# A change to a kernel

A Trainium2 kernel in raw Bass. Each change is traced through the code before it is run; then its result is given, and at the end why.

## The inputs

From the reference program:

~~~python
kernel_name = 'mk_seq_preln_d2_jaxref_r8_de47d8'
~~~

The reference program's inputs, by name, type and shape:

~~~text
L0_attn_x: float32 [32, 256, 128]
L0_attn_Wa: float32 [128, 128]
L0_attn_Wx: float32 [128, 128]
L0_attn_ba: float32 [128]
L0_attn_bx: float32 [128]
L0_attn_Lam: float32 [128]
L0_ffn_router_w: float32 [128, 14]
L0_ffn_w1: float32 [14, 128, 256]
L0_ffn_b1: float32 [14, 256]
L0_ffn_w2: float32 [14, 256, 128]
L0_ffn_b2: float32 [14, 128]
L1_attn_in_proj_w: float32 [800, 128]
L1_attn_conv_w: float32 [512, 1, 4]
L1_attn_conv_b: float32 [512]
L1_attn_dt_bias: float32 [32]
L1_attn_A_log: float32 [32]
L1_attn_D: float32 [32]
L1_attn_norm_w: float32 [256]
L1_attn_out_proj_w: float32 [128, 256]
L1_ffn_norm_scale: float32 [128]
L1_ffn_gate_w: float32 [128, 8]
L1_ffn_gate_b: float32 [8]
L1_ffn_mlp1_w: float32 [8, 128, 512]
L1_ffn_mlp1_b: float32 [8, 512]
L1_ffn_mlp2_w: float32 [8, 256, 128]
L1_ffn_mlp2_b: float32 [8, 128]
~~~

## The kernel

This version passes the check below. Parts that the changes do not touch are left out, as marked.

~~~python
from contextlib import ExitStack
import concourse.bass as bass
from concourse import mybir
F32 = mybir.dt.float32
BF16 = mybir.dt.bfloat16
I32 = mybir.dt.int32
ALU = mybir.AluOpType
ACT = mybir.ActivationFunctionType
AX = mybir.AxisListType
P = 128
D = 128
SEQ = 256
NB = 32
NT = NB * SEQ // P
# ... lines 15 to 17 left out
E1, F1, H1 = 8, 512, 256
NJ0 = -(-(NT + E0) // 4) * 4
NJ1 = -(-(2 * NT + E1) // 4) * 4
NH, HD, ST, DI = 32, 8, 128, 256
Q = 64
NC = SEQ // Q
# ... lines 24 to 63 left out
def setup(nc, m, d):
    with ExitStack() as ctx:
# ... lines 66 to 74 left out
        def _(e):
# ... lines 76 to 80 left out
            dm(m.Gw[:], d.L1_ffn_gate_w)
# ... lines 82 to 85 left out
            dm(m.hv[0:NH, 0:1], col(d.L1_attn_dt_bias))
            dm(m.hv[0:NH, 1:2], col(d.L1_attn_A_log))
# ... lines 88 to 92 left out
            dm(m.Dh[:], d.L1_attn_D.rearrange("(o h) -> o h", o=1).broadcast_to([P, NH]))
            dm(m.gb[:], d.L1_ffn_gate_b.rearrange("(o h) -> o h", o=1).broadcast_to([P, E1]))
# ... lines 95 to 102 left out
        def _(e):
# ... lines 104 to 116 left out
            for b in range(2):
                c(e.memset(m.rh[:, b, :], 0.0))
                for r in range(3):
                    v = m.rh[32 * r:32 * r + 32, b, :].rearrange("p (h l) -> p h l", l=Q)
                    c(e.affine_select(out=v, in_=v, compare_op=ALU.not_equal, fill=-1.0, base=0,
                                      pattern=[[-1, NH], [0, Q]], channel_multiplier=1))
# ... lines 123 to 148 left out
        def _(e):
# ... lines 150 to 155 left out
            c(e.activation(m.hv[0:NH, 2:3], m.hv[0:NH, 1:2], ACT.Exp))
            c(e.mul(m.hv[0:NH, 3:4], m.hv[0:NH, 2:3], -1.0))
# ... lines 158 to 167 left out
        def _(e):
# ... lines 169 to 171 left out
            for k in range(7):
                n = 32 if k == 6 else P
                c(e.tensor_copy(m.WinT[:, k * 128:k * 128 + n], pT[:, k // 4, (k % 4) * 128:(k % 4) * 128 + n]))
# ... lines 175 to 177 left out
            c(e.tensor_scalar(m.Gw[:], m.Gw[:], m.vec[:, 3:4], None, ALU.mult))
def rglru(nc, m, d):
    W = TPS * P
    with ExitStack() as ctx:
# ... lines 182 to 185 left out
        xnT, hT = sb("xnT", [P, 4, W]), sb("hT", [P, 2, W])
# ... lines 187 to 192 left out
        (s_mva, s_xn, s_xT, s_xnT, s_gates, s_tr, s_ti, s_ex, s_at, s_sq, s_rt, s_gi, s_y, s_yT, s_x1, s_mvb, s_hn,
         s_hT, s_hTs, s_log, s_lgd, s_hst0, s_hst1, c_st, c_rs, c_rs2, c_bt) = (sem(n) for n in
            ("mva", "xn", "xT", "xnT", "gates", "tr", "ti", "ex", "at", "sq", "rt", "gi", "y", "yT", "x1", "mvb",
             "hn", "hT", "hTs", "log", "lgd", "hst0", "hst1", "cst", "crs", "crs2", "cbt"))
# ... lines 197 to 200 left out
        def _(e):
            def pre(j, b, q):
# ... lines 203 to 205 left out
                for t in range(TPS):
                    e.bn_stats(sta[:, b, t, :], m.X[:, bass.ds(j * TPS + t, 1), :].rearrange("p c d -> p (c d)")).then_inc(c_st, 1)
# ... lines 208 to 211 left out
            def norm(j, b, mv, rs, out, chain, done):
                e.wait_ge(chain, j * 2 + 2)
                for t in range(TPS):
                    e.tensor_scalar(out[:, b, t, :], m.X[:, bass.ds(j * TPS + t, 1), :].rearrange("p c d -> p (c d)"),
# ... lines 216 to 225 left out
            def decay(j, b, q):
                e.wait_ge(s_ex, j + 1)
                e.tensor_scalar(at[:, b, :], ex[:, b, :], m.vec[:, 4:5], 1.0, ALU.mult, ALU.min).then_inc(s_at, 1)
                e.wait_ge(s_at, j + 1)
                e.tensor_tensor(sq[:, b, :], at[:, b, :], at[:, b, :], ALU.mult).then_inc(s_sq, 1)
                e.wait_ge(s_ti, j + 1)
                e.scalar_tensor_tensor(out=gi[:, b, :], in0=ti[:, b, :], scalar=1.0, in1=xnT[:, b, :],
                                       op0=ALU.add, op1=ALU.mult).then_inc(s_gi, 1)
            def scan(j, b, q):
# ... lines 235 to 238 left out
                for g in range(2):
                    v = slice(g * SEQ, (g + 1) * SEQ)
                    ins = e.tensor_tensor_scan(yf[:, b, v], at[:, b, v], bt[:, b, v], 0.0, ALU.mult, ALU.add)
                ins.then_inc(s_y, 1)
            def post(j, b, q):
                e.wait_ge(s_yT, j + 1)
                x = m.X[:, bass.ds(j * TPS, TPS), :].rearrange("p c d -> p (c d)")
# ... lines 246 to 248 left out
                for t in range(TPS):
                    e.bn_stats(stb[:, b, t, :], m.X[:, bass.ds(j * TPS + t, 1), :].rearrange("p c d -> p (c d)")).then_inc(c_rs2, 1)
# ... lines 251 to 254 left out
            def logits(j, b, q):
                e.wait_ge(s_log, j + 1)
                e.tensor_copy(m.lg0[:, bass.ds(j * TPS, TPS), :],
                              pL[:, 0:TPS * E0].rearrange("p (t k) -> p t k", k=E0)).then_inc(s_lgd, 1)
            pipeline(e, NS1, [(3, post), (2, scan), (0, pre), (1, decay), (3, post_norm), (0, pre_norm), (4, logits)])
# ... lines 260 to 273 left out
        def _(e):
            for b in range(2):
                e.dma_start(m.junk[0:1, b:b + 1], d.x[0:1, b:b + 1]).then_inc(s_hst[b], 16)
            def store(j, b, q):
                e.wait_ge(s_hn, j * TPS + TPS)
                e.dma_start(m.h0[bass.ds(j * W, W), :].rearrange("(c p) f -> p c f", p=P), hn[:, b]).then_inc(s_hst[b], 16)
# ... lines 280 to 283 left out
        def _(e):
# ... lines 285 to 312 left out
            def logits(j, b, q):
# ... lines 314 to 316 left out
                for t in range(TPS):
                    ins = e.matmul(pL[:, t * E0:(t + 1) * E0], hT[:, b, t * P:(t + 1) * P], m.Wr[:], start=True, stop=True)
# ... lines 319 to 321 left out
        def _(e):
# ... lines 323 to 327 left out
            def tanhs(j, b, q):
                e.wait_ge(s_gates, j + 1)
                e.activation(tr[:, b, :], pR[:], ACT.Tanh, bias=m.vec[:, 5:6], scale=0.5).then_inc(s_tr, 1)
                e.activation(ti[:, b, :], pI[:], ACT.Tanh, bias=m.vec[:, 6:7], scale=0.5).then_inc(s_ti, 1)
                e.wait_ge(s_tr, j + 1)
                e.activation(ex[:, b, :], tr[:, b, :], ACT.Exp, bias=m.cst[:, 0:1], scale=-0.5 * LN8).then_inc(s_ex, 1)
            def root(j, b, q):
                e.wait_ge(s_sq, j + 1)
                e.activation(rt[:, b, :], sq[:, b, :], ACT.Sqrt, bias=m.cst[:, 1:2], scale=-0.25).then_inc(s_rt, 1)
            def ht(j, b, q):
                e.wait_ge(s_hT, j + 1)
                e.copy(hT[:, b, :], pH[:]).then_inc(s_hTs, 1)
            pipeline(e, NS1, [(2, root), (1, tanhs), (4, ht), (0, xnt)])
def route(nc, m, d, layer):
    E, K, NJ = ((E0, 1, NJ0), (E1, 2, NJ1))[layer]
    lg = (m.lg0, m.lg1)[layer]
    with ExitStack() as ctx:
# ... lines 345 to 365 left out
        lgv = lg[:].rearrange("p t k -> p k t")
# ... lines 367 to 369 left out
        def _(e):
# ... lines 371 to 438 left out
            for k in range(K):
                base = k * NT
                def match(j, b, q, k=k, base=base):
                    if not (k == 0 and isinstance(j, int) and j < 2):
                        e.wait_ge(s_used, j + (base - 1))
                    lan = lanef[:, k, bass.ds(j, 1)]
                    tl = tilf[:, k, bass.ds(j, 1)]
                    e.tensor_scalar(mb[:, b, :], m.ioc[:, 0:P], lan, None, ALU.is_equal).then_inc(s_m, 1)
                    e.tensor_scalar(ma[:, b, :], m.ioc[:, 0:NJ], tl, m.idp1[:, bass.ds(j, 1)],
# ... lines 448 to 482 left out
def experts(nc, m, d, layer):
    E, NJ, F = ((E0, NJ0, F0), (E1, NJ1, F1))[layer]
# ... lines 485 to 488 left out
    with ExitStack() as ctx:
# ... lines 490 to 492 left out
        ix, xs, xT = sb("ix", 1, I32), sb("xs", D), sb("xT", D)
        hb, hh, hT = sb("hb", F), sb("hh", 256), sb("hT", 256)
# ... lines 495 to 497 left out
        s_xTp, s_xT, s_h, s_hb, s_hh, s_hTp, s_hT, s_y, s_yo, s_gm, s_sg, s_ln, s_gl, s_ix = (
            sem(n) for n in ("xTp", "xT", "h", "hb", "hh", "hTp", "hT", "y", "yo", "gm", "sg", "ln", "gl", "ix"))
# ... lines 500 to 503 left out
        def expert_registers(e):
            regs = [e.alloc_register(f"expert{layer}_{i}") for i in range(2 * R)]
            def load(turn):
                e.load(regs, ex[0:1, bass.ds(turn * R, 2 * R)])
# ... lines 508 to 512 left out
        def _(e):
            def index(j, b, q):
# ... lines 515 to 517 left out
                e.tensor_copy(ix[:, b, :], src[:, bass.ds(j, 1)]).then_inc(s_ix, 1)
            def gather(j, b, q):
# ... lines 520 to 523 left out
                e.indirect_dma_start(xs[:, b, :], None, hd, bass.IndirectOffsetOnAxis(ap=ix[:, b, :], axis=0)).then_inc(s_gat[b], 16)
# ... lines 525 to 532 left out
        def _(e):
            load_experts, expert = expert_registers(e)
            def turn_x(j, b, q):
# ... lines 536 to 538 left out
                e.transpose(pX[:, b % 2, 0:P], xs[:, b, :], m.ident[:]).then_inc(s_xTp, 1)
            def up(j, b, q):
# ... lines 541 to 544 left out
                e.matmul(pH[:, b % 2, 0:F], xT[:, b, :], w1[:, bass.ds(r, 1), :].rearrange("p o f -> p (o f)"), start=True, stop=True).then_inc(s_h, 1)
# ... lines 546 to 552 left out
            def down(j, b, q):
# ... lines 554 to 557 left out
                for c in range(2):
                    ins = e.matmul(pY[:, b % 2, 0:P], hT[:, b, c * P:(c + 1) * P],
                                   w2[:, bass.ds(r * 2 + c, 1), :].rearrange("p o f -> p (o f)"), start=c == 0, stop=c == 1)
# ... lines 561 to 563 left out
        def _(e):
# ... lines 565 to 569 left out
            def act(j, b, q):
# ... lines 571 to 575 left out
                else:
# ... lines 577 to 579 left out
                    e.activation(sg[:, b, :], g[:, b, :], ACT.Sigmoid, scale=1.702).then_inc(s_sg, 1)
            def ht(j, b, q):
# ... lines 582 to 584 left out
                e.copy(hT[:, b, :], pT[:, b % 2, 0:256]).then_inc(s_hT, 1)
            pipeline(e, NJ, [(7, ht), (3, xt), (5, act)], R)
        @block.vector
        def _(e):
            load_experts, expert = expert_registers(e)
            def bias1(j, b, q):
# ... lines 591 to 595 left out
                e.tensor_tensor(hb[:, b, :], pH[:, b % 2, 0:F], b1[:, bass.ds(r, 1), :].rearrange("p o f -> p (o f)"), ALU.add).then_inc(s_hb, 1)
            def clip(j, b, q):
                hv = hb[:, b, :].rearrange("p (f two) -> p f two", two=2)
# ... lines 599 to 601 left out
                e.tensor_scalar(g[:, b, :], hv[:, :, 0], 7.0, None, ALU.min).then_inc(s_gm, 1)
                e.tensor_scalar(ln[:, b, :], hv[:, :, 1], 7.0, -7.0, ALU.min, ALU.max).then_inc(s_ln, 1)
# ... lines 604 to 608 left out
            def bias2(j, b, q):
# ... lines 610 to 613 left out
                e.tensor_tensor(yo[:, b, :], pY[:, b % 2, 0:P], b2[:, bass.ds(r, 1), :].rearrange("p o f -> p (o f)"), ALU.add).then_inc(s_yo, 1)
            pipeline(e, NJ, [(DOWN, bias2)] + [(5, glu)] * layer + [(UP, bias1)] + [(UP, clip)] * layer, R, load_experts)
        @block.sync
        def _(e):
            def store(j, b, q):
                e.wait_ge(s_yo, j + 1)
                e.dma_start(ys[bass.ds(j * P, P), :], yo[:, b, :]).then_inc(s_sto[b], 16)
# ... lines 621 to 623 left out
def mamba(nc, m, d):
    with ExitStack() as ctx:
        sb = lambda n, s, t=F32: ctx.enter_context(nc.sbuf_tensor("m_" + n, s, t))
        sem = lambda n: m.sem("m_" + n)
        yg, un, uT = sb("yg", [P, 2, 2, D]), sb("un", [P, 2, 2, D]), sb("uT", [P, 2, SEQ])
        sta, mva, rsa = sb("sta", [P, 2, 2, 6]), sb("mva", [P, 2, 2, 2]), sb("rsa", [P, 2, 2, 2])
        stc, mvc, rsc = sb("stc", [P, 2, 2, 6]), sb("mvc", [P, 2, 2, 2]), sb("rsc", [P, 2, 6, 2])
        acc, xc = sb("acc", [P, 4, SEQ]), sb("xc", [P, 4, SEQ])
        dtr, dab, dln, dmx = (sb(n, [NH, SEQ]) for n in ("dtr", "dab", "dln", "dmx"))
        dt, dA, acs = sb("dt", [NH, 2, SEQ]), sb("dA", [NH, SEQ]), sb("acs", [NH, 2, SEQ])
        nr, r2 = sb("nr", [NH, SEQ]), sb("r2", [NH, 2 * Q])
        p1, p2, pm = sb("p1", [NH, SEQ]), sb("p2", [NH, SEQ]), sb("pm", [NH, SEQ], BF16)
        ew, dtt = sb("ew", [P, 2, 2, 4, NH]), sb("dtt", [P, 2, 2, NH])
        xs, xd, sz = (sb(n, [P, 2, 2, DI]) for n in ("xs", "xd", "sz"))
        xdt = sb("xdt", [P, 2, DI])
        cbs, cbm = sb("cbs", [P, 2, 384]), sb("cbm", [P, 2, 2, Q])
        x1, x23, x3b = sb("x1", [Q, 2, DI]), sb("x23", [P, 2, 2, DI]), sb("x3b", [Q, 2, DI])
        E, M = sb("E", [P, 2, 512]), sb("M", [P, 4, 512])
        t1, y, gt, gT = sb("t1", [P, 2, DI]), sb("y", [P, 2, DI]), sb("gt", [P, 2, 2, DI]), sb("gT", [P, 512])
        ss, rr = sb("ss", [P, 2, 2]), sb("rr", [P, 2, 2, 2])
        h1, hT = sb("h1", [P, 2, 2, D]), sb("hT", [P, SEQ])
        done_with = m.lg0[:].rearrange("p t k -> p (t k)")
        v = done_with[:, 0:4 * D].rearrange("p (b t f) -> p b t f", b=2, t=2)
        sqj = done_with[:, 4 * D:4 * D + DI]
        bank = [ctx.enter_context(nc.psum_tensor(f"m_b{k}", [P, 512], F32)) for k in range(4)]
        pArg = ctx.enter_context(nc.psum_tensor("m_arg", [P, 2, 512], F32))
        pD = ctx.enter_context(nc.psum_tensor("m_D", [P, 2, 512], F32))
        k = {n: sem(n) for n in (
            "x2", "mva", "cst", "rs", "un", "uT_p", "uT", "conv_p", "dt_p", "z_p", "xp", "acc0", "acc", "xc", "sz",
            "dtr", "dtc", "sp", "dtv", "hmv", "hm", "acs", "p", "q", "lp", "rows", "argd", "arg", "E", "M", "D", "O",
            "t1", "xd0", "xd", "Y", "gt", "ss", "rr", "gT_p", "gT", "out", "x3", "mvc", "cst3", "rs3", "v", "h1",
            "hT_p", "hT", "gate", "lg", "x4", "hm_p", "ew", "xT_p", "cb_p", "xs", "cbs", "xdt", "xm", "xoff", "x23",
# ... lines 656 to 671 stand in the diff
                i = place - back
                other, name = uses[i % len(uses)]
                jj = j + (lag - other) + i // len(uses)
                if isinstance(j, int):
                    if jj < 0:
                        if i // len(uses) < -8:
                            return
                        continue
                    if jj >= NB:
                        continue
                e.wait_ge(k[name], jj + 1)
                return
        def tiles(j, n=2):
            return m.X[:, bass.ds(j * 2, n), :]
        row = lambda a: a.rearrange("p c d -> p (c d)")
        @block.sync
        def _(e):
            e.dma_start(m.w1b, d.L1_ffn_mlp1_w.rearrange("e p f -> p e f")).then_inc(k["w"], 16)
            e.dma_start(m.b1b, d.L1_ffn_mlp1_b.rearrange("(o e) f -> o e f", o=1).broadcast_to([P, E1, F1])).then_inc(k["w"], 16)
            e.dma_start(m.w2b, d.L1_ffn_mlp2_w.rearrange("e (c p) f -> p (e c) f", p=P)).then_inc(k["w"], 16)
            e.dma_start(m.b2b, d.L1_ffn_mlp2_b.rearrange("(o e) f -> o e f", o=1).broadcast_to([P, E1, D])).then_inc(k["w"], 16)
# ... lines 693 to 701 left out
                    for c in range(2):
                        o = t * 128 + c * Q
                        e.dma_start(m.rh[96 + 3 * c:99 + 3 * c, t, :].rearrange("r (h l) -> r h l", l=Q),
                                    m.lp[0:96, b, o:o + Q]).then_inc(k[f"rows{t}"], 16)
                return piece
            def store(j, b, q):
                e.wait_ge(k["h1"], j * 2 + 2)
                e.dma_start(m.h1d[bass.ds(j * SEQ, SEQ), :].rearrange("(c p) f -> p c f", p=P), h1[:, b]).then_inc(s_st[b], 16)
            pipeline(e, NB, timeline([(43.5, store), (21.5, rows(0)), (24.5, rows(1))]))
            e.wait_ge(k["w"], 64)
            for b in range(2):
                e.wait_ge(s_st[b], 16 * (NB // 2 + 1))
        @block.tensor
# ... lines 715 to 725 stand in the diff
                    ins.then_inc(k["conv_p"], 1)
# ... lines 727 to 733 stand in the diff
            def exponents(u):
                def piece(j, b, q):
                    t = u // 4
                    if u % 4 == 0:
                        e.wait_ge(k[f"rows{t}"], j * 32 + 32)
                    if not (early(j, 1) and u < 2):
                        e.wait_ge(k["E"], j * 8 + (u - 1))
                    e.matmul(pArg[:, u % 2, :], m.lp[0:102, b, t * P:(t + 1) * P],
                             m.rh[0:102, t, (u % 4) * 512:(u % 4 + 1) * 512], start=True, stop=True).then_inc(k["arg"], 1)
                return piece
            def diagonal(u):
                def piece(j, b, q):
                    t = u // 4
                    e.wait_ge(k["M"], j * 8 + (u + 1))
                    if u == 0:
                        e.wait_ge(k["xm"], j * 2 + 2)
                    if u % 4 == 0 and not early(j, 1):
                        e.wait_ge(k["Y"], j * 8 + 4 * (t - 1))
                    for i in range(4):
                        hp = (u % 4) * 4 + i
                        ins = e.matmul(pD[:, t, hp * 32:hp * 32 + 32], M[:, u % 4, i * P:(i + 1) * P],
                                       m.xm[:, b, t, hp * 32:hp * 32 + 32], start=True, stop=True)
                    ins.then_inc(k["D"], 1)
                return piece
            def off_diagonal(j, b, q):
# ... lines 759 to 765 stand in the diff
                e.matmul(O[0:Q, DI:2 * DI], cbs[:, b, P:P + Q], x23[:, b, 0, :], start=True, stop=True)
                e.matmul(O[Q:P, DI:2 * DI], cbs[:, b, P + Q:2 * P], x23[:, b, 1, :], start=True, stop=False, skip_group_check=True)
                e.matmul(O[Q:P, DI:2 * DI], cbs[0:Q, b, 2 * P + Q:3 * P], x3b[:, b, :], start=False, stop=True,
                         skip_group_check=True).then_inc(k["O"], 1)
# ... lines 770 to 807 stand in the diff
                                       m.WoT[:, c, :], start=c == 0, stop=c == 1)
# ... lines 809 to 821 stand in the diff
            pipeline(e, NB, timeline(
# ... lines 823 to 830 stand in the diff
            e.preload_act_table_set("natural_log_exp_and_others")
            def softplus(j, b, q):
# ... lines 833 to 839 stand in the diff
                e.activation(dab[:], dab[:], ACT.Exp, scale=-1.0).then_inc(k["dtc"], 1)
                e.wait_ge(k["dtc"], j * 3 + 2)
                if not early(j, 1):
                    e.wait_ge(k["dtv"], j)
                e.activation(dln[:], dab[:], ACT.Ln, bias=m.cst[0:NH, 2:3], scale=1.0).then_inc(k["dtc"], 1)
            def conv_input(h):
                def piece(j, b, q):
                    if not early(j, 2):
                        e.wait_ge(k["acc"], j * 4 - 4)
                    if not early(j, 1):
                        e.wait_ge(k["xc"], j)
                    e.wait_ge(k["conv_p"], j * 2 + (h + 1))
                    e.copy(m.xp[:, b, 2 * h:2 * h + 2, 3:3 + SEQ], bank[h][:].rearrange("p (c l) -> p c l", c=2)).then_inc(k["xp"], 1)
                    for c in range(2):
                        ch = 2 * h + c
                        ins = e.activation(acc[:, ch, :], bank[h][:, c * SEQ:(c + 1) * SEQ], ACT.Identity,
                                           bias=m.cb[:, ch:ch + 1], scale=m.cw[:, ch, 3:4])
                    ins.then_inc(k[("acc0a", "acc0")[h]], 1)
                return piece
            def part0(j, b, q):
# ... lines 860 to 865 left out
            def part1(j, b, q):
# ... lines 867 to 870 left out
            def part2(j, b, q):
# ... lines 872 to 875 left out
            def keep_uT(j, b, q):
# ... lines 877 to 879 left out
                e.copy(uT[:, b, :], bank[0][:, 0:SEQ]).then_inc(k["uT"], 1)
            def decay(u):
                def piece(j, b, q):
                    e.wait_ge(k["arg"], j * 8 + (u + 1))
                    if not (early(j, 1) and u < 2):
                        e.wait_ge(k["M"], j * 8 + (u - 1))
                    e.activation(E[:, u % 2, :], pArg[:, u % 2, :], ACT.Exp).then_inc(k["E"], 1)
                return piece
            def boundary_decays(j, b, q):
                e.wait_ge(k["hm_p"], j + 1)
                if not early(j, 2):
                    e.wait_ge(k["t1"], j - 1)
# ... lines 892 to 894 left out
                e.activation(ew[:, b].rearrange("p t k h -> p (t k h)"), bank[0][:, 0:2 * P], ACT.Exp)
                e.copy(dtt[:, b].rearrange("p t h -> p (t h)"), bank[0][:, 2 * P:2 * P + 2 * NH]).then_inc(k["ew"], 1)
            def silu(j, b, q):
# ... lines 898 to 904 left out
                e.activation(sz[:, b].rearrange("p t f -> p (t f)"), bank[2][:], ACT.Silu).then_inc(k["sz"], 1)
                e.preload_act_table_set("natural_log_exp_and_others")
            def keep_x(j, b, q):
# ... lines 908 to 911 left out
                e.copy(xs[:, b].rearrange("p t f -> p (t f)"), bank[1][:]).then_inc(k["xs"], 1)
            def keep_bc(j, b, q):
# ... lines 914 to 917 left out
                e.copy(cbs[:, b, :], bank[2][:, 0:384]).then_inc(k["cbs"], 1)
            def spread_x(j, b, q):
# ... lines 920 to 925 left out
            def square_sum(t):
                def piece(j, b, q):
                    e.wait_ge(k["gt"], j * 2 + (t + 1))
                    if not early(j, 2):
                        e.wait_ge(k["rr"], j * 2 - 2)
                    if not (early(j, 1) and t == 0):
                        e.wait_ge(k["ss"], j * 2 + t)
                    e.activation(sqj, gt[:, b, t, :], ACT.Square, accum_out=ss[:, b, t:t + 1]).then_inc(k["ss"], 1)
                return piece
            def keep_gT(j, b, q):
                e.wait_ge(k["gT_p"], j + 1)
                if not early(j, 1):
                    e.wait_ge(k["out"], j)
                e.copy(gT[:], bank[1][:]).then_inc(k["gT"], 1)
            def scale_h(j, b, q):
                e.wait_ge(k["rs3"], j * 6 + 6)
                e.wait_ge(k["v"], j * 2 + 2)
                e.wait_ge(s_st[b], q * 16 + 16)
                if not early(j, 2):
                    e.wait_ge(k["hT_p"], j - 1)
                for t in range(2):
                    e.mul(h1[:, b, t, :], v[:, b, t, :], rsc[:, b, 5, t:t + 1]).then_inc(k["h1"], 1)
            def keep_hT(j, b, q):
                e.wait_ge(k["hT_p"], j + 1)
                if not early(j, 1):
# ... lines 951 to 961 stand in the diff
                if not early(j, 2):
                    e.wait_ge(k["hm_p"], j - 1)
                    e.wait_ge(k["q"], j * 2 - 2)
                e.wait_ge(k["dtr"], j + 1)
                e.tensor_scalar(dmx[:], dtr[:], 0.0, None, ALU.max).then_inc(k["sp"], 1)
                e.wait_ge(k["sp"], j + 1)
                e.wait_ge(k["dtc"], j * 3 + 3)
                e.tensor_tensor(dt[:, b, :], dmx[:], dln[:], ALU.add).then_inc(k["dtv"], 1)
                e.wait_ge(k["dtv"], j + 1)
                e.tensor_scalar(dA[:], dt[:, b, :], m.hv[0:NH, 3:4], None, ALU.mult).then_inc(k["dA"], 1)
                e.wait_ge(k["dA"], j + 1)
                e.tensor_tensor_scan(acs[:, b, :], m.rst[0:NH, :], dA[:], 0.0, ALU.mult, ALU.add).then_inc(k["acs"], 1)
            def boundary_sums(j, b, q):
# ... lines 975 to 978 left out
                c(e.tensor_tensor(nr[:].rearrange("h (c l) -> h c l", l=Q), a[:, :, Q - 1:Q].broadcast_to([NH, NC, Q]), a, ALU.subtract))
# ... lines 980 to 987 left out
            def taps(*steps):
                def piece(j, b, q):
                    for h, tap in steps:
                        for ch in (2 * h, 2 * h + 1):
                            if tap == 0:
                                e.wait_ge(k["xp"], j * 2 + (h + 1))
                                e.wait_ge(k[("acc0a", "acc0")[h]], j + 1)
                            else:
                                e.wait_ge(k["cst"], j * 8 + (4 * h + 2 * (tap - 1) + ch % 2 + 1))
                            ins = e.scalar_tensor_tensor(out=acc[:, ch, :], in0=m.xp[:, b, ch, tap:tap + SEQ],
                                                         scalar=m.cw[:, ch, tap:tap + 1], in1=acc[:, ch, :],
                                                         op0=ALU.mult, op1=ALU.add)
                            ins.then_inc(k["cst"] if tap < 2 else k["acc"], 1)
                return piece
            def add_expert(j, b, q):
                e.wait_ge(k["yg"], j * 32 + 32)
                for t in range(2):
                    x = m.X[:, bass.ds(j * 2 + t, 1), :].rearrange("p c d -> p (c d)")
                    e.scalar_tensor_tensor(out=x, in0=yg[:, b, t, :], scalar=m.wt0[:, bass.ds(j * 2 + t, 1)], in1=x,
# ... lines 1007 to 1011 left out
                for t in range(2):
                    e.bn_stats(sta[:, b, t, :], m.X[:, bass.ds(j * 2 + t, 1), :].rearrange("p c d -> p (c d)")).then_inc(k["mva"], 1)
# ... lines 1014 to 1017 left out
            def norm_u(j, b, q):
# ... lines 1019 to 1021 left out
                for t in range(2):
                    e.tensor_scalar(un[:, b, t, :], m.X[:, bass.ds(j * 2 + t, 1), :].rearrange("p c d -> p (c d)"),
                                    mva[:, b, t, 0:1], rsa[:, b, 1, t:t + 1], ALU.subtract, ALU.mult).then_inc(k["un"], 1)
            def masked(u):
                def piece(j, b, q):
                    e.wait_ge(k["E"], j * 8 + (u + 1))
                    if u == 0:
                        e.wait_ge(k["cbm"], j * 4 + 4)
                    if not (early(j, 1) and u < 4):
                        e.wait_ge(k["D"], j * 8 + (u - 3))
                    e.scalar_tensor_tensor(out=M[:, u % 4, :].rearrange("p (h l) -> p h l", l=Q),
                                           in0=E[:, u % 2, :].rearrange("p (h l) -> p h l", l=Q), scalar=1.0,
                                           in1=cbm[:, b, u // 4, :].unsqueeze(1).broadcast_to([P, 8, Q]),
                                           op0=ALU.min, op1=ALU.mult).then_inc(k["M"], 1)
                return piece
            def far(j, b, q):
# ... lines 1038 to 1040 left out
                dec = lambda p0, p1_, t: ew[p0:p1_, b, t, 0, :].unsqueeze(2).broadcast_to([p1_ - p0, NH, HD])
                hv = lambda a: a.rearrange("p (h e) -> p h e", e=HD)
                e.tensor_tensor(hv(t1[Q:P, 0, :]), hv(bank[2][Q:P, 0:DI]), dec(Q, P, 0), ALU.mult)
                e.tensor_tensor(hv(t1[:, 1, :]), hv(bank[2][:, DI:2 * DI]), dec(0, P, 1), ALU.mult).then_inc(k["t1"], 1)
            def own(t):
                def piece(j, b, q):
                    e.wait_ge(k["D"], j * 8 + 4 * (t + 1))
                    e.wait_ge(k["xd"], j * 2 + (t + 1))
                    if not early(j, 1):
                        e.wait_ge(k["gt"], j * 2 + (t - 1))
                    for a in range(2):
                        for c in range(2):
                            o = y[c * Q:(c + 1) * Q, t].rearrange("p (h a e) -> p h a e", a=2, e=HD)[:, :, a, :]
                            i1 = xd[c * Q:(c + 1) * Q, b, t].rearrange("p (h a e) -> p h a e", a=2, e=HD)[:, :, a, :]
                            i0 = pD[a * Q:(a + 1) * Q, t].rearrange("p (h a c e) -> p h a c e", a=2, c=2, e=HD)[:, :, a, c, :]
                            e.tensor_tensor(o, i0, i1, ALU.add).then_inc(k["Y"], 1)
                return piece
            def times_dt(j, b, q):
                e.wait_ge(k["xs"], j + 1)
                e.wait_ge(k["ew"], j + 1)
# ... lines 1061 to 1063 left out
                e.tensor_tensor(xdt[:].rearrange("p t (h e) -> p (t h) e", e=HD), xs[:, b].rearrange("p t (h e) -> p (t h) e", e=HD),
                                dtt[:, b].rearrange("p t h -> p (t h)").unsqueeze(2).broadcast_to([P, 2 * NH, HD]), ALU.mult).then_inc(k["xdt"], 1)
            def times_decays(j, b, q):
# ... lines 1067 to 1069 left out
                e.tensor_tensor(x23[:, b].rearrange("p i (h e) -> p i h e", e=HD),
                                xdt[:, 0, :].rearrange("p (h e) -> p h e", e=HD).unsqueeze(1).broadcast_to([P, 2, NH, HD]),
                                ew[:, b, 0, 2:4, :].unsqueeze(3).broadcast_to([P, 2, NH, HD]), ALU.mult).then_inc(k["x23"], 1)
            def residual(j, b, q):
                e.wait_ge(k["out"], j + 1)
                e.wait_ge(k["rr"], j * 2 + 2)
                for t in range(2):
                    x = m.X[:, bass.ds(j * 2 + t, 1), :].rearrange("p c d -> p (c d)")
                    ins = e.scalar_tensor_tensor(out=x, in0=bank[3][:, t * P:(t + 1) * P], scalar=rr[:, b, 1, t:t + 1], in1=x,
                                                 op0=ALU.mult, op1=ALU.add)
                ins.then_inc(k["x3"], 1)
                e.wait_ge(k["x3"], j + 1)
# ... lines 1082 to 1084 left out
                for t in range(2):
                    e.bn_stats(stc[:, b, t, :], m.X[:, bass.ds(j * 2 + t, 1), :].rearrange("p c d -> p (c d)")).then_inc(k["mvc"], 1)
                e.wait_ge(k["mvc"], j * 4 + 2)
                alone(e, m)
                for t in range(2):
                    e.bn_aggr(mvc[:, b, t, :], stc[:, b, t, :]).then_inc(k["mvc"], 1)
            def normalise(j, b, q):
                e.wait_ge(k["rs3"], j * 6 + 6)
                if not early(j, 2):
                    e.wait_ge(k["h1"], j * 2 - 2)
                for t in range(2):
                    e.tensor_scalar(v[:, b, t, :], m.X[:, bass.ds(j * 2 + t, 1), :].rearrange("p c d -> p (c d)"),
                                    mvc[:, b, t, 0:1], rsc[:, b, 1, t:t + 1], ALU.subtract, ALU.mult).then_inc(k["v"], 1)
                e.wait_ge(k["v"], j * 2 + 2)
                x = tiles(j)
                e.tensor_tensor(x, x, v[:, b], ALU.add).then_inc(k["x4"], 1)
            def gate_logits(j, b, q):
                e.wait_ge(k["gate"], j + 1)
# ... lines 1103 to 1113 stand in the diff
        def _(e):
            def fetch(j, b, q):
                if not early(j, 1):
                    e.wait_ge(k["yg"], j * 32)
                alone(e, m)
                e.tensor_copy(m.idx[:, 0:2], m.pos0[:, bass.ds(j * 2, 2)]).then_inc(k["idx"], 1)
                e.wait_ge(k["idx"], j + 1)
                if not early(j, 2):
                    e.wait_ge(k["x2"], j * 2 - 2)
                alone(e, m)
                for t in range(2):
                    e.indirect_dma_start(yg[:, b, t, :], None, m.y0, bass.IndirectOffsetOnAxis(ap=m.idx[:, t:t + 1], axis=0)).then_inc(k["yg"], 16)
            def rstd_u(j, b, q):
                e.wait_ge(k["mva"], j * 4 + 4)
# ... lines 1128 to 1133 left out
            def rest1(j, b, q):
                e.wait_ge(k["p"], j * 3 + 1)
                e.tensor_tensor(p1[:], acs[:, b, :], m.lp[0:32, b, :], ALU.subtract).then_inc(k["q"], 1)
            def rest2(j, b, q):
# ... lines 1138 to 1140 left out
            def times_D(j, b, q):
                e.wait_ge(k["xs"], j + 1)
                if not early(j, 2):
                    e.wait_ge(k["Y"], j * 8 - 8)
                hv = lambda a: a.rearrange("p t (h e) -> p t h e", e=HD)
                e.tensor_tensor(hv(xd[:, b]), hv(xs[:, b]), m.Dh[:].unsqueeze(1).unsqueeze(3).broadcast_to([P, 2, NH, HD]), ALU.mult).then_inc(k["xd0"], 1)
            def add_far(j, b, q):
                e.wait_ge(k["t1"], j + 1)
                e.wait_ge(k["xd0"], j + 1)
                fetched(j)
                e.tensor_tensor(xd[Q:P, b, 0, :], xd[Q:P, b, 0, :], t1[Q:P, 0, :], ALU.add).then_inc(k["xd"], 1)
                e.wait_ge(k["xd"], j * 2 + 1)
                e.tensor_tensor(xd[:, b, 1, :], xd[:, b, 1, :], t1[:, 1, :], ALU.add).then_inc(k["xd"], 1)
            def gated(t):
                def piece(j, b, q):
                    e.wait_ge(k["Y"], j * 8 + 4 * (t + 1))
                    e.wait_ge(k["sz"], j + 1)
                    if not early(j, 2):
                        e.wait_ge(k["gT_p"], j - 1)
                        e.wait_ge(k["ss"], j * 2 - 2)
                    e.tensor_tensor(gt[:, b, t], y[:, t], sz[:, b, t], ALU.mult).then_inc(k["gt"], 1)
                return piece
            def chunk_decays(j, b, q):
# ... lines 1164 to 1167 left out
                w = lambda t, i: ew[0:Q, b, t, i, :].unsqueeze(2).broadcast_to([Q, NH, HD])
# ... lines 1169 to 1172 left out
            def causal_bc(j, b, q):
                e.wait_ge(k["cbs"], j + 1)
# ... lines 1175 to 1177 left out
                for t in range(2):
                    for g in range(2):
                        r = slice(g * Q, (g + 1) * Q)
                        e.tensor_tensor(cbm[r, b, t, :], cbs[r, b, t * 2 * P + g * Q:t * 2 * P + (g + 1) * Q], m.causal[r, :], ALU.mult).then_inc(k["cbm"], 1)
                        e.wait_ge(k["cbm"], j * 4 + (t * 2 + g + 1))
            def rstd_gated(j, b, q):
                e.wait_ge(k["ss"], j * 2 + 2)
                if not early(j, 2):
                    e.wait_ge(k["x3"], j - 1)
# ... lines 1187 to 1189 left out
                c(e.tensor_tensor(rr[:, b, 1, :], rr[:, b, 0, :], m.mhalf[:, 0:2], ALU.pow))
            def rstd_h(j, b, q):
                e.wait_ge(k["mvc"], j * 4 + 4)
                if not early(j, 2):
                    e.wait_ge(k["h1"], j * 2 - 2)
                alone(e, m)
                c = Chain(e, k["rs3"], 6, j, m)
                var = mvc[:, b, :, 1]
                r = lambda i: rsc[:, b, i, :]
                c(e.tensor_scalar(r(0), var, EPS, None, ALU.add))
                c(e.tensor_tensor(r(1), r(0), m.mhalf[:, 0:2], ALU.pow))
                c(e.tensor_tensor(r(2), r(1), r(1), ALU.mult))
                c(e.tensor_tensor(r(3), r(2), var, ALU.mult))
# ... lines 1203 to 1210 stand in the diff
        ix = ctx.enter_context(nc.sbuf_tensor("c_ix", [P, 4, 2], I32))
        sem = lambda n: m.sem("c_" + n)
        s_ix, s_a, s_x, s_out = (sem(n) for n in ("ix", "a", "x", "out"))
        s_g = [sem(f"g{i}") for i in range(4)]
        block = ctx.enter_context(nc.Block())
        @block.gpsimd
        def _(e):
            def gather(q, b, first):
                if not first:
                    e.wait_ge(s_x, q * 4 + (b - 3))
                alone(e, m)
                t = q * 4 + b
                e.tensor_copy(ix[:, b, :], m.pos1[:, :, bass.ds(t, 1)].rearrange("p k o -> p (k o)")).then_inc(s_ix, 1)
                e.wait_ge(s_ix, t + 1)
                alone(e, m)
                for i in range(2):
                    e.indirect_dma_start(yg[:, b, i, :], None, m.y1, bass.IndirectOffsetOnAxis(ap=ix[:, b, i:i + 1], axis=0)).then_inc(s_g[b], 16)
# ... lines 1228 to 1233 left out
        def _(e):
            with e.Fori(0, NT // 4, 1) as q:
                for b in range(4):
                    t = q * 4 + b
                    x = m.X[:, bass.ds(t, 1), :].rearrange("p c d -> p (c d)")
                    e.wait_ge(s_g[b], q * 32 + 32)
                    for i, s in ((0, s_a), (1, s_x)):
                        e.scalar_tensor_tensor(out=x, in0=yg[:, b, i, :], scalar=m.wt1[:, i, bass.ds(t, 1)], in1=x,
# ... lines 1242 to 1245 left out
        def _(e):
            with e.Fori(0, NT // 4, 1) as q:
                e.wait_ge(s_x, q * 4 + 4)
                e.dma_start(out[bass.ds(q * 4 * P, 4 * P), :].rearrange("(c p) f -> p c f", p=P),
                            m.X[:, bass.ds(q * 4, 4), :]).then_inc(s_out, 16)
# ... lines 1251 to 1253 left out
def build(nc, d, out):
    m = Memory()
    with ExitStack() as ctx:
# ... lines 1257 to 1271 left out
        m.Wr, m.Gw, m.gb = sb("Wr", [P, E0]), sb("Gw", [P, E1]), sb("gb", [P, E1])
        m.vec = sb("vec", [P, 8])
        m.hv = sb("hv", [P, 4])
        m.cw, m.cb, m.Dh = sb("cw", [P, 4, 4]), sb("cb", [P, 4]), sb("Dh", [P, NH])
        m.WinT, m.WoT = sb("WinT", [P, 800]), sb("WoT", [P, 2, D])
        m.ident, m.ones = sb("ident", [P, P]), sb("ones", [P, P])
        m.onesb, m.before = sb("onesb", [P, P], BF16), sb("before", [P, P], BF16)
        m.causal, m.ioc = sb("causal", [P, Q]), sb("ioc", [P, NJ1])
        m.idp1, m.mhalf, m.cst = sb("idp1", [P, NT]), sb("mhalf", [P, 4]), sb("cst", [P, 4])
        m.rst = sb("rst", [P, SEQ])
        m.rh, m.lp = sb("rh", [P, 2, 2048], BF16), sb("lp", [P, 2, SEQ], BF16)
        m.hm, m.xm, m.xp = sb("hm", [P, 2, SEQ]), sb("xm", [P, 2, 2, 512]), sb("xp", [P, 2, 4, 3 + SEQ])
        m.junk, m.junka, m.junkv = sb("junk", [P, 8]), sb("junka", [P, 1]), sb("junkv", [P, 1])
        m.lg0, m.lg1 = sb("lg0", [P, NT, E0]), sb("lg1", [P, NT, E1])
# ... lines 1286 to 1293 left out
        m.w1b, m.b1b, m.w2b, m.b2b = cut(0, E1, F1), cut(4096, E1, F1), cut(8192, 2 * E1, D), cut(10240, E1, D)
# ... lines 1295 to 1306 left out
def kernel(**inputs):
# ... lines 1308 to 1312 left out
    for name, value in inputs.items():
        a = np.ascontiguousarray(value)
        if name == "L0_attn_x":
            a = a.reshape(NB * SEQ, D)
# ... lines 1317 to 1319 left out
    out = nc.dram_tensor("out_dram", (NB * SEQ, D), F32, kind="ExternalOutput").ap()
    build(nc, d, out)
    r = run(nc, [arrays], core_ids=[0])
    return r.results[0]["out_dram"].reshape(NB, SEQ, D)
~~~

## The check

Each version is built for the chip and then run in the instruction-level simulator with its race detector on. The run must end, and the outputs must be finite and agree with the reference within bounds. A version can fail by a data race, a semaphore race, a deadlock, NaN or inf, wrong values, a read of memory that it has not written, or a refusal by the build. The simulator fills memory that was never written with NaN and refuses most reads of bytes that still belong to an earlier tile.

## Change 1, to the kernel above

~~~diff
--- before.py
+++ after.py
@@ -656,16 +656,17 @@
             "cbm", "idx", "yg", "dA", "rows0", "rows1", "w")}
         s_st = [sem("st0"), sem("st1")]
         block = ctx.enter_context(nc.Block())
-        BANK = {"ew": (0, 18.5), "uT": (0, 14.0), "acc0a": (0, 15.5),
-                "acc0": (1, 16.5), "hT": (1, 44.0), "gT": (1, 38.0), "xs": (1, 23.0),
-                "t1": (2, 25.8), "sz": (2, 20.2), "cbs": (2, 23.1),
-                "lg": (3, 45.0), "x3": (3, 39.2), "dtr": (3, 15.4)}
+        BANK = {"ew": ("0", 18.5), "uT": ("0", 13.8), "acc0a": ("0", 15.0),
+                "acc0": ("1", 16.2), "hT": ("1", 43.4), "gT": ("1", 37.0), "xs": ("1", 23.4),
+                "t1": ("2", 26.2), "sz": ("2", 20.2), "cbs": ("2", 23.5),
+                "x3": ("3 left", 38.7), "lg": ("3 left", 45.3), "dtr": ("3 right", 14.8)}
         USES = {n: [(int(at // 8), name) for name, (bank_, at) in sorted(BANK.items(), key=lambda x: x[1][1] % 8) if bank_ == n]
-                for n in range(4)}
+                for n in ("0", "1", "2", "3 left", "3 right")}
         at = {name: time for name, (_, time) in BANK.items()}
+        UNIT = (26.0, 26.85, 27.7, 28.55, 29.4, 31.5, 32.35, 33.2)
         k["acc0a"] = sem("acc0a")
-        def bank_free(e, n, me, j):
-            uses = USES[n]
+        def bank_free(e, me, j):
+            uses = USES[BANK[me][0]]
             place = [u[1] for u in uses].index(me)
             lag = uses[place][0]
             for back in range(1, len(uses) * 12):
@@ -715,11 +716,11 @@
         def _(e):
             def project_dt(j, b, q):
                 e.wait_ge(k["uT"], j + 1)
-                bank_free(e, 3, "dtr", j)
-                e.matmul(bank[3][0:NH, 0:SEQ], m.WinT[:, 768:800], uT[:, b, :], start=True, stop=True).then_inc(k["dt_p"], 1)
+                bank_free(e, "dtr", j)
+                e.matmul(bank[3][0:NH, SEQ:2 * SEQ], m.WinT[:, 768:800], uT[:, b, :], start=True, stop=True).then_inc(k["dt_p"], 1)
             def project_conv(h):
                 def piece(j, b, q):
-                    bank_free(e, h, ("acc0a", "acc0")[h], j)
+                    bank_free(e, ("acc0a", "acc0")[h], j)
                     for c in range(2):
                         w = 256 + (2 * h + c) * P
                         ins = e.matmul(bank[h][:, c * SEQ:(c + 1) * SEQ], m.WinT[:, w:w + P], uT[:, b, :], start=True, stop=True)
@@ -727,7 +728,7 @@
                 return piece
             def turn_u(j, b, q):
                 e.wait_ge(k["un"], j * 2 + 2)
-                bank_free(e, 0, "uT", j)
+                bank_free(e, "uT", j)
                 for t in range(2):
                     ins = e.transpose(bank[0][:, t * P:(t + 1) * P], un[:, b, t, :], m.ident[:])
                 ins.then_inc(k["uT_p"], 1)
@@ -759,7 +760,7 @@
                 e.wait_ge(k["x23"], j + 1)
                 e.wait_ge(k["xoff"], j + 1)
                 e.wait_ge(k["cbs"], j + 1)
-                bank_free(e, 2, "t1", j)
+                bank_free(e, "t1", j)
                 alone(e, m)
                 O = bank[2]
                 e.matmul(O[Q:P, 0:DI], cbs[0:Q, b, Q:P], x1[:, b, :], start=True, stop=True)
@@ -770,38 +771,38 @@
             def turn_decays(j, b, q):
                 e.wait_ge(k["hm"], j + 1)
                 e.wait_ge(k["dtv"], j + 1)
-                bank_free(e, 0, "ew", j)
+                bank_free(e, "ew", j)
                 for t in range(2):
                     e.transpose(bank[0][:, t * P:(t + 1) * P], m.hm[:, b, t * P:(t + 1) * P], m.ident[:])
                 for t in range(2):
                     ins = e.transpose(bank[0][:, 2 * P + t * NH:2 * P + (t + 1) * NH], dt[:, b, t * P:(t + 1) * P], m.ident[0:NH, 0:NH])
                 ins.then_inc(k["hm_p"], 1)
             def project_z(j, b, q):
-                bank_free(e, 2, "sz", j)
+                bank_free(e, "sz", j)
                 for t in range(2):
                     ins = e.matmul(bank[2][:, t * DI:(t + 1) * DI], uT[:, b, t * P:(t + 1) * P], m.WinT[:, 0:DI], start=True, stop=True)
                 ins.then_inc(k["z_p"], 1)
             def turn_x(j, b, q):
                 e.wait_ge(k["xc"], j + 1)
-                bank_free(e, 1, "xs", j)
+                bank_free(e, "xs", j)
                 for t in range(2):
                     for c in range(2):
                         ins = e.transpose(bank[1][:, t * DI + c * P:t * DI + (c + 1) * P], xc[:, c, t * P:(t + 1) * P], m.ident[:])
                 ins.then_inc(k["xT_p"], 1)
             def product_bc(j, b, q):
-                bank_free(e, 2, "cbs", j)
+                bank_free(e, "cbs", j)
                 e.matmul(bank[2][:, 0:SEQ], xc[:, 2, 0:P], xc[:, 3, :], start=True, stop=True)
                 e.matmul(bank[2][:, SEQ:SEQ + P], xc[:, 2, P:SEQ], xc[:, 3, P:SEQ], start=True, stop=True).then_inc(k["cb_p"], 1)
             def turn_gated(j, b, q):
                 e.wait_ge(k["gt"], j * 2 + 2)
-                bank_free(e, 1, "gT", j)
+                bank_free(e, "gT", j)
                 for c in range(2):
                     for t in range(2):
                         ins = e.transpose(bank[1][:, c * SEQ + t * P:c * SEQ + (t + 1) * P], gt[:, b, t, c * P:(c + 1) * P], m.ident[:])
                 ins.then_inc(k["gT_p"], 1)
             def project_out(j, b, q):
                 e.wait_ge(k["gT"], j + 1)
-                bank_free(e, 3, "x3", j)
+                bank_free(e, "x3", j)
                 for t in range(2):
                     for c in range(2):
                         ins = e.matmul(bank[3][:, t * P:(t + 1) * P], gT[:, c * SEQ + t * P:c * SEQ + (t + 1) * P],
@@ -809,13 +810,13 @@
                 ins.then_inc(k["out"], 1)
             def turn_h(j, b, q):
                 e.wait_ge(k["h1"], j * 2 + 2)
-                bank_free(e, 1, "hT", j)
+                bank_free(e, "hT", j)
                 for t in range(2):
                     ins = e.transpose(bank[1][:, t * P:(t + 1) * P], h1[:, b, t, :], m.ident[:])
                 ins.then_inc(k["hT_p"], 1)
             def gate(j, b, q):
                 e.wait_ge(k["hT"], j + 1)
-                bank_free(e, 3, "lg", j)
+                bank_free(e, "lg", j)
                 for t in range(2):
                     ins = e.matmul(bank[3][:, t * E1:(t + 1) * E1], hT[:, t * P:(t + 1) * P], m.Gw[:], start=True, stop=True)
                 ins.then_inc(k["gate"], 1)
@@ -823,8 +824,8 @@
                 [(at["uT"], turn_u), (at["dtr"], project_dt), (at["acc0a"], project_conv(0)), (at["acc0"], project_conv(1)),
                  (at["ew"], turn_decays), (at["sz"], project_z), (at["xs"], turn_x), (at["cbs"], product_bc),
                  (at["t1"], off_diagonal)]
-                + [(24.5 + u + 0.01 * (u < 2), exponents(u)) for u in range(8)]
-                + [(26.9 + u, diagonal(u)) for u in range(8)]
+                + [(25.0, exponents(0)), (25.1, exponents(1))] + [(UNIT[u] + 0.4, exponents(u + 2)) for u in range(6)]
+                + [(UNIT[u] + 1.0, diagonal(u)) for u in range(8)]
                 + [(at["gT"], turn_gated), (at["x3"], project_out), (at["hT"], turn_h), (at["lg"], gate)]))
         @block.scalar
         def _(e):
@@ -833,7 +834,7 @@
                 e.wait_ge(k["dt_p"], j + 1)
                 if not early(j, 1):
                     e.wait_ge(k["sp"], j)
-                e.activation(dtr[:], bank[3][0:NH, 0:SEQ], ACT.Identity, bias=m.hv[0:NH, 0:1], scale=1.0).then_inc(k["dtr"], 1)
+                e.activation(dtr[:], bank[3][0:NH, SEQ:2 * SEQ], ACT.Identity, bias=m.hv[0:NH, 0:1], scale=1.0).then_inc(k["dtr"], 1)
                 e.wait_ge(k["dtr"], j + 1)
                 e.activation(dab[:], dtr[:], ACT.Abs).then_inc(k["dtc"], 1)
                 e.wait_ge(k["dtc"], j * 3 + 1)
@@ -951,11 +952,11 @@
                     e.wait_ge(k["gate"], j)
                 e.copy(hT[:], bank[1][:, 0:SEQ]).then_inc(k["hT"], 1)
             pipeline(e, NB, timeline(
-                [(15.1, keep_uT), (15.7, softplus), (16.05, conv_input(0)), (17.1, conv_input(1)),
-                 (18.2, part0), (19.2, part1), (20.2, part2), (19.1, boundary_decays), (22.05, silu), (23.3, keep_x),
-                 (23.6, keep_bc), (25.0, spread_x)]
-                + [(26.0 + u, decay(u)) for u in range(8)]
-                + [(33.05, square_sum(0)), (37.6, square_sum(1)), (38.1, keep_gT), (43.05, scale_h), (44.3, keep_hT)]))
+                [(14.05, keep_uT), (15.55, softplus), (15.9, conv_input(0)), (17.0, conv_input(1)),
+                 (18.4, part0), (19.4, part1), (20.4, part2), (19.2, boundary_decays), (22.1, silu), (24.0, keep_x),
+                 (24.1, keep_bc), (25.6, spread_x)]
+                + [(UNIT[u], decay(u)) for u in range(8)]
+                + [(32.8, square_sum(0)), (36.9, square_sum(1)), (37.7, keep_gT), (42.9, scale_h), (44.3, keep_hT)]))
         @block.vector
         def _(e):
             def running_sums(j, b, q):
@@ -1103,11 +1104,11 @@
                 e.tensor_tensor(m.lg1[:, bass.ds(j * 2, 2), :], bank[3][:, 0:2 * E1].rearrange("p (t k) -> p t k", t=2),
                                 m.gb[:].unsqueeze(1).broadcast_to([P, 2, E1]), ALU.add).then_inc(k["lg"], 1)
             pipeline(e, NB, timeline(
-                [(11.2, add_expert), (13.2, norm_u), (16.2, running_sums), (17.2, boundary_sums), (18.25, taps((0, 0), (0, 1))),
-                 (20.25, taps((0, 2), (1, 0))), (21.25, taps((1, 1), (1, 2))), (24.1, times_dt), (25.1, times_decays),
-                 (27.4, far)]
-                + [(26.3 + u, masked(u)) for u in range(8)]
-                + [(31.4, own(0)), (35.9, own(1)), (39.7, residual), (42.4, normalise), (45.5, gate_logits)]))
+                [(6.5, add_expert), (11.0, norm_u), (16.4, running_sums), (17.4, boundary_sums), (18.2, taps((0, 0), (0, 1))),
+                 (19.9, taps((0, 2), (1, 0))), (21.0, taps((1, 1), (1, 2))), (24.7, times_dt), (25.2, times_decays),
+                 (27.2, far)]
+                + [(UNIT[u] + 0.3, masked(u)) for u in range(8)]
+                + [(30.3, own(0)), (35.3, own(1)), (39.3, residual), (42.1, normalise), (46.2, gate_logits)]))
             e.wait_ge(k["w"], 64)
             e.tensor_scalar(m.w1b, m.w1b, m.vec[:, 3:4], None, ALU.mult).then_inc(k["lg"], 1)
         @block.gpsimd
@@ -1203,8 +1204,8 @@
                 c(e.tensor_scalar(r(4), r(3), EPS, None, ALU.add))
                 c(e.tensor_tensor(r(5), r(4), m.mhalf[:, 0:2], ALU.pow))
             pipeline(e, NB, timeline(
-                [(6.1, fetch), (12.1, rstd_u), (18.6, rest1), (19.6, rest2), (24.6, chunk_decays), (25.0, causal_bc),
-                 (26.1, times_D), (28.1, add_far), (32.1, gated(0)), (37.1, gated(1)), (38.7, rstd_gated), (40.2, rstd_h)]))
+                [(4.5, fetch), (8.1, rstd_u), (18.8, rest1), (19.8, rest2), (25.3, chunk_decays), (24.8, causal_bc),
+                 (26.1, times_D), (28.1, add_far), (31.0, gated(0)), (36.2, gated(1)), (37.8, rstd_gated), (40.2, rstd_h)]))
 def combine(nc, m, out):
     with ExitStack() as ctx:
         yg = ctx.enter_context(nc.sbuf_tensor("c_yg", [P, 4, 2, D], F32))
~~~

### Trace

1. The hunks, in order.
 - Bank table: keys become strings, bank 3 is divided into "3 left" (`x3`, `lg`) and "3 right" (`dtr`), times move, `UNIT` appears, and `bank_free` drops its bank argument.
 - `project_dt`: output moves to `bank[3][0:NH, SEQ:2 * SEQ]`, that is columns 256..511 on partitions 0..31.
 - Eleven other `bank_free` calls, including the conv, `turn_u`, `off_diagonal`, `turn_x`, `project_out`, `turn_h` and `gate` calls: only the argument list changes.
 - Tensor timeline: `exponents` and `diagonal` follow `UNIT`.
 - `softplus`: reads the moved columns of bank 3.
 - Scalar, vector and gpsimd timelines: new times only.

2. Are the new operands legal? Each bank is `[P, 512]` F32, 2 KiB per partition, so columns 256..511 lie inside it. Both `project_dt` output and `softplus` input name the same 32 partitions by 256 columns, and `dtr` is `[NH, SEQ]`. Shapes agree, nothing grows, and one matmul stays inside one bank.

3. Does `bank_free` still work with string keys? `USES[BANK[me][0]]` is defined for all five keys. For "3 right" there is one use, `dtr`, lag int(14.8 // 8) = 1. With back = 1, i = -1, so jj = j - 1 and the wait is `dtr >= j`. For j = 0 each jj is negative until i // 1 < -8 returns. At j = 16 the wait is 16, and at j = 31 it is 31, which the previous `softplus` supplies.

4. "3 left": sorted by time modulo 8, `lg` (5.3, lag 5) precedes `x3` (6.7, lag 4). `x3` at j: i = 0, jj = j - 1, so it waits `lg >= j`. `lg` at j: i = -1, jj = j + 1 - 1 = j, so it waits `x3 >= j + 1`. The left half is thus protected against itself on first, middle and last trips.

5. Banks 0, 1 and 2. Bank 0 order is `ew` 2.5, `uT` 5.8, `acc0a` 7.0: `ew` j waits `acc0a` j + 1, `uT` waits `ew` j, and `acc0a` waits `uT` j + 1. Bank 1 order is `acc0` 0.2, `hT` 3.4, `gT` 5.0, `xs` 7.4: `acc0` waits `xs` of j - 1 (issued at 15.4, before 16.2), and `hT` waits `acc0` of j + 3 (issued at 40.2, before 43.4). Bank 2 order is `t1` 2.2, `sz` 4.2, `cbs` 7.5: `sz` waits `t1` of j - 1, whose `far` comes at 19.2, before 20.2. Each wait points to an earlier place, so these three banks close.

6. Can the reordered exponent units deadlock? `exponents(2)` at 26.4 needs E 8j + 1 from `decay(0)` at 26.0. `masked(0)` at 26.3 feeds `diagonal(0)` at 27.0. `masked(4)` at 29.7 needs D 8j + 1, already issued. `exponents(1)` of j + 1 at 33.1 needs E 8j + 8 from `decay(7)` at 33.2; that needs M 8j + 6 from `masked(5)` at 31.8, which needs D 8j + 2. No wait leads back to the blocked tensor queue. `own(0)` at 30.3 follows `diagonal(3)` at 29.55, and `diagonal(4)` at 30.4 needs Y 8j, from `own(1)` of j - 1 at 27.3. No cycle appears.

7. Do consumers that lack a wait keep their place? `project_conv(0)` reads `uT` without its own wait, but `project_dt` at 14.8 still precedes 15.0 in the tensor queue and carries `uT >= j + 1`. `product_bc` at 23.5 still follows `turn_x` at 23.4, which waits `xc`. The early `fetch` at 4.5 keeps `x2 >= j * 2 - 2` for its two-deep `yg` and `yg >= j * 32` for `m.idx`. The body of `timeline` is left out; the times are read as positions with a period of 8, as `at // 8` indicates.

8. What orders the two halves of bank 3? Before, the `dtr`, `lg` and `x3` users shared one list, so each tensor write waited until the preceding reader of the whole bank had finished. That chain between halves is now removed. Disjoint columns do not suffice: the Trainium skill's PSUM page says that two engines on the same bank and 32-partition quadrant collide even at disjoint columns, reads against reads included, and that guarding must go by bank and quadrant.

9. Run it: `project_out` for j = 0 comes at 38.7. `project_dt` for j = 3 comes at 14.8 + 24 = 38.8, the next tensor place. It waits `uT >= 4`, from `keep_uT` at 38.05, and `dtr >= 3`. Neither involves residual 0. Meanwhile vector `residual` 0 waits `out >= 1` and `rr >= 2`, then reads `bank[3][:, t * P:(t + 1) * P]` on all partitions, so quadrant 0 as well. `project_dt` 3 writes quadrant 0 of the same physical bank with no wait on `x3 >= 1`, and `residual` has no wait on `dt_p`. The pair is unordered and adjacent in the plan.

10. Is there an indirect order? The shared tensor queue orders `project_out` 0 before `project_dt` 3, but not `residual` 0 before it: the only new tensor-side waits in between are `uT` and `dtr`. In the other direction `out` is raised before `project_dt` 3, so it says nothing of its end. `softplus` 3, at 39.55 on scalar, also reads the right half beside `residual` at 39.3; its waits `dt_p` and `sp` do not name `x3`. The same pattern recurs at every middle j, for example 16 with 19, and ends at 28 with 31.

11. The cleared bits are a separate question. `project_dt` with `start=True` clears quadrant 0 of the bank, but each `project_out` pair c = 0, c = 1 is issued without another piece between, and the next group starts itself. Finished sums are data and are not erased, so this does not give wrong sums.

12. Weighing: no deadlock, shape fault or missing writer is found in the printed lines. The one fault is unordered vector, scalar and tensor access to bank 3, quadrant 0, first possible at `residual` 0 against `project_dt` 3. The forecast is a PSUM bank conflict; what remains open is whether the detector judges by bank or by byte, since the bytes themselves do not overlap.

Verdict before the run: it fails with a data race (chance of passing: 36 in 100).

### Result

The version failed with a data race.

~~~text
PsumBankConflict: PSUM bank conflict (core 0): DVE READ(m_b3) and the earlier PE WRITE(m_b3) both use PSUM bank 3, partitions 0-31, and nothing orders them: the earlier instruction is PE instruction #982 and engine DVE is only synchronized with PE instructions through #981.
Prior Instruction I-3662 :  PE Matmult wait:S[m_dtr]>=3 out=[dt.float32@m_b3_set+256:[[512, 32], [1, 256]]] in=[dt.float32@m_uT_set+256:[[512, 128], [1, 256]], dt.float32@WinT_set+768:[[800, 128], [1, 32]]] start_tensor_calc=True stop_tensor_calc=True tile_size=(128, 32) tile_position=(0, 0)  update:S[m_dt_p]++1
Current Instruction I-6293 : DVE TensorScalarPtr wait:S[m_rr]>=2 out=[dt.float32@X_set:[[8192, 128], [1, 128]]] in=[dt.float32@m_b3_set:[[512, 128], [1, 128]], dt.float32@m_rr_set+2:[[8, 128], [1, 1]], dt.float32@X_set:[[8192, 128], [1, 128]]] op0=AluOpType.mult reverse0=False op1=AluOpType.add reverse1=False apply_transpose=False is_tensor_scalar_addr=False is_scalar_tensor_tensor=True is_tensor_tensor_scan=False negate_second_output=False 
~~~

## Trying a fix

Step 9 already found this fault: PE matmul #982, waiting `m_dtr` >= 3, is `project_dt` 3 writing columns from 256, and the DVE instruction waiting `m_rr` >= 2 is `residual` 0. One bank key restores the missing `x3` wait and covers `lg` and `softplus` too.

~~~diff
--- before.py
+++ after.py
@@ -660,7 +660,7 @@
                 "acc0": ("1", 16.2), "hT": ("1", 43.4), "gT": ("1", 37.0), "xs": ("1", 23.4),
                 "t1": ("2", 26.2), "sz": ("2", 20.2), "cbs": ("2", 23.5),
-                "x3": ("3 left", 38.7), "lg": ("3 left", 45.3), "dtr": ("3 right", 14.8)}
+                "x3": ("3", 38.7), "lg": ("3", 45.3), "dtr": ("3", 14.8)}
         USES = {n: [(int(at // 8), name) for name, (bank_, at) in sorted(BANK.items(), key=lambda x: x[1][1] % 8) if bank_ == n]
-                for n in ("0", "1", "2", "3 left", "3 right")}
+                for n in ("0", "1", "2", "3")}
         at = {name: time for name, (_, time) in BANK.items()}
         UNIT = (26.0, 26.85, 27.7, 28.55, 29.4, 31.5, 32.35, 33.2)
~~~

The order becomes `lg` 5.3, `x3` 6.7, `dtr` 6.8: `project_dt` j waits `x3` >= j - 2, `gate` j waits `dtr` >= j + 4, `project_out` j waits `lg` >= j. Residual 0 at 39.3 needs only earlier work at 38.7 and 37.8, so holding the tensor queue at 38.8 should not deadlock. These waits match the passing kernel's. A second fault in the retimed left-out pieces is the remaining risk. Chance of passing: 88 in 100.

The patched version passed the check.

The pass bears out the shared key: real waits again order every pair of accesses to bank 3 in quadrant 0, which cures the fault. It does not bear it out on a chip, where the patched version was not run. Given up is the change's separation of `dtr` from `x3` and `lg`, with the overlap it allowed. The move of `dtr` to columns 256..511 stays but no longer buys that freedom, and neither it nor the retiming was tested alone.

## Why change 1 failed

The deciding rule is that a bank and quadrant count, and bytes do not; it comes from the Trainium skill's PSUM page. Before the change one list held all three users of bank 3, so `dtr` at 15.4 waited for `x3 >= j - 2`. With its own key "3 right" it waits only for `dtr >= j`, and nothing orders it with `residual`. The page reports errors and wrong data measured for TensorE writes against VectorE reads at disjoint columns. On a chip the same error, and wrong data in the read, would be expected if the two overlap in time; this kernel was not run there.

The trace in hindsight. The forecast was right, and step 9 decided it. One remark in step 7 is false, without effect on the forecast: `project_conv(0)` does carry its own wait on `uT`, because its `bank_free` call for `acc0a` waits for `uT >= j + 1`, as step 5 itself derives. Step 7 read times as positions of period 8 although the body of `timeline` is left out; the adjacent #981 and #982 fit that reading. Step 12's doubt, "by bank or by byte", is settled: by bank and partitions 0-31. The scalar read of `softplus` 3 beside `residual`, in step 10, is not named by the message; the shared key of the patched version orders it too, since `project_dt` 3 now waits for `x3 >= 1` and `softplus` 3 waits for `dt_p`.

To carry over. When a change splits one PSUM bank into separately tracked column halves, check that every write and read in one half is still ordered with those of other engines in the other half wherever they share a 32-partition quadrant; disjoint columns give no protection.
